# Setup weight-transpose handshake folded into the down-projection semaphores, with every wait on that pair renumbered

A Trainium2 kernel in raw Bass, reviewed for correctness before it was run.

## The reference

~~~python
import numpy as np
import jax
import jax.numpy as jnp
def _softmax(x, axis=-1):
    return jax.nn.softmax(x, axis=axis)
def _gelu(x):
    return jax.nn.gelu(x, approximate=True)
def _silu(x):
    return jax.nn.silu(x)
def _sigmoid(x):
    return jax.nn.sigmoid(x)
def _layernorm(x, axis=-1, eps=1e-05):
    m = jnp.mean(x, axis=axis, keepdims=True)
    v = jnp.var(x, axis=axis, keepdims=True)
    return (x - m) / jnp.sqrt(v + eps)
def _scatter_add(tgt, idx, src, axis=0):
    return tgt.at[idx].add(src)
def _segment_sum(src, seg, n):
    return jax.ops.segment_sum(src, seg, n)
kernel_name = 'mk_flamingo_gated_d1_seqx_r8_226d17'
def setup_inputs(seed: int=0):
    np.random.seed(seed)
    _w = jnp.asarray
    def _rec_inputs():
        import jax
        import jax.numpy as jnp
        _rk = jax.random.key(seed)
        x = -0.0003929 + 0.9999 * jax.random.normal(jax.random.fold_in(_rk, 1), (32, 128, 128), jnp.float32)
        _lenS = 128 - jax.random.randint(jax.random.fold_in(_rk, 7), (32,), 0, max(1, 128 // 4) + 1, jnp.int32)
        _lenS2 = 77 - jax.random.randint(jax.random.fold_in(_rk, 8), (32,), 0, max(1, 77 // 4) + 1, jnp.int32)
        _ctx_1024P = jax.random.normal(jax.random.fold_in(_rk, 11), (32, 16, 128), jnp.float32)
        _ctx_1024c = jax.random.dirichlet(jax.random.fold_in(_rk, 511), 0.3 * jnp.ones((16,), jnp.float32), (32, 77))
        _ctx_1024t = jnp.einsum('bsk,bkd->bsd', _ctx_1024c, _ctx_1024P)
        _ctx_1024t = _ctx_1024t * jax.lax.rsqrt(jnp.mean(jnp.square(_ctx_1024t)) + 1e-12) * 0.953939
        ctx_1024 = 2.81802e-05 + 1.00001 * (_ctx_1024t + 0.3 * jax.random.normal(jax.random.fold_in(_rk, 611), (32, 77, 128), jnp.float32))
        _g = jax.random.normal(jax.random.fold_in(_rk, 9001), (2, 1), jnp.float32)
        _g = jnp.sign(_g) * jnp.maximum(jnp.abs(_g), 1.0) + (_g == 0) * 1.0
        g_xattn = _g[0]
        g_ffn = _g[1]
        return (x, ctx_1024, g_xattn, g_ffn)
    x, ctx_1024, g_xattn, g_ffn = _rec_inputs()
    def _L0_xattn_setup():
        import jax, jax.numpy as jnp
        import numpy as np
        B, TQ, TV, H = (8, 256, 256, 128)
        LN_EPS = 1e-05
        key = jax.random.key(seed)
        k1, k2, k3, k4 = jax.random.split(key, 4)
        query = jax.random.normal(k1, (B, TQ, H), dtype=jnp.float32)
        value = jax.random.normal(k2, (B, TV, H), dtype=jnp.float32)
        bound = 1.0 / np.sqrt(2 * H)
        W = jax.random.uniform(k3, (H, 2 * H), minval=-bound, maxval=bound, dtype=jnp.float32)
        b = jax.random.uniform(k4, (H,), minval=-bound, maxval=bound, dtype=jnp.float32)
        gamma = jnp.ones((H,), dtype=jnp.float32)
        beta = jnp.zeros((H,), dtype=jnp.float32)
        return {'query': query, 'value': value, 'W': W, 'b': b, 'gamma': gamma, 'beta': beta}
    _L0_xattn_all = _L0_xattn_setup()
    _L0_xattn_in = {k: v for k, v in _L0_xattn_all.items() if k in ('W', 'b', 'gamma', 'beta')}
    del _L0_xattn_all
    def _L0_ffn_setup():
        import jax, jax.numpy as jnp
        import numpy as np
        B, S, H = (4, 256, 128)
        D = 256
        E = 8
        K = 2
        key = jax.random.key(seed)
        ks = jax.random.split(key, 8)
        w = lambda k, shape: jax.random.normal(k, shape, jnp.float32) * 0.02
        return {'hidden_states': jax.random.normal(ks[0], (B, S, H), jnp.float32), 'gate_w': w(ks[1], (H, E)), 'w_gate': w(ks[2], (E, H, D)), 'w_up': w(ks[3], (E, H, D)), 'w_down': w(ks[4], (E, D, H)), 'ws_gate': w(ks[5], (H, D)), 'ws_up': w(ks[6], (H, D)), 'ws_down': w(ks[7], (D, H))}
    _L0_ffn_all = _L0_ffn_setup()
    _L0_ffn_in = {k: v for k, v in _L0_ffn_all.items() if k in ('gate_w', 'w_gate', 'w_up', 'w_down', 'ws_gate', 'ws_up', 'ws_down')}
    del _L0_ffn_all
    return {'x': x, 'ctx_1024': ctx_1024, 'g_xattn': g_xattn, 'g_ffn': g_ffn, 'L0_xattn_W': _L0_xattn_in['W'], 'L0_xattn_b': _L0_xattn_in['b'], 'L0_xattn_gamma': _L0_xattn_in['gamma'], 'L0_xattn_beta': _L0_xattn_in['beta'], 'L0_ffn_gate_w': _L0_ffn_in['gate_w'], 'L0_ffn_w_gate': _L0_ffn_in['w_gate'], 'L0_ffn_w_up': _L0_ffn_in['w_up'], 'L0_ffn_w_down': _L0_ffn_in['w_down'], 'L0_ffn_ws_gate': _L0_ffn_in['ws_gate'], 'L0_ffn_ws_up': _L0_ffn_in['ws_up'], 'L0_ffn_ws_down': _L0_ffn_in['ws_down']}
def reference(x, ctx_1024, g_xattn, g_ffn, L0_xattn_W, L0_xattn_b, L0_xattn_gamma, L0_xattn_beta, L0_ffn_gate_w, L0_ffn_w_gate, L0_ffn_w_up, L0_ffn_w_down, L0_ffn_ws_gate, L0_ffn_ws_up, L0_ffn_ws_down):
    import jax
    import jax.numpy as jnp
    def _L0_xattn_ref(query, value, W, b, gamma, beta):
        import jax, jax.numpy as jnp
        import numpy as np
        B, TQ, TV, H = (8, 256, 256, 128)
        LN_EPS = 1e-05
        score = jnp.einsum('bqh,bvh->bqv', query, value)
        attn = jax.nn.softmax(score, axis=-1)
        context = jnp.einsum('bqv,bvh->bqh', attn, value)
        combined = jnp.concatenate((context, query), axis=2)
        proj = jnp.einsum('bqk,hk->bqh', combined, W) + b
        mean = jnp.mean(proj, axis=-1, keepdims=True)
        var = jnp.mean(jnp.square(proj - mean), axis=-1, keepdims=True)
        out = (proj - mean) * jax.lax.rsqrt(var + LN_EPS) * gamma + beta
        return out
    def _L0_ffn_ref(hidden_states, gate_w, w_gate, w_up, w_down, ws_gate, ws_up, ws_down):
        import jax, jax.numpy as jnp
        import numpy as np
        B, S, H = (4, 256, 128)
        D = 256
        E = 8
        K = 2
        b, s, h = hidden_states.shape
        x = hidden_states.reshape(-1, h)
        scores = jax.nn.softmax(x @ gate_w, axis=-1)
        topk_w, topk_idx = jax.lax.top_k(scores, K)
        topk_w = topk_w / (jnp.sum(topk_w, axis=-1, keepdims=True) + 1e-20)
        onehot = jax.nn.one_hot(topk_idx, E, dtype=x.dtype)
        w_per_expert = jnp.einsum('nke,nk->ne', onehot, topk_w)
        y = jnp.zeros_like(x)
        for e in range(E):
            hid = jax.nn.silu(x @ w_gate[e]) * (x @ w_up[e])
            y = y + w_per_expert[:, e:e + 1] * (hid @ w_down[e])
        shared = jax.nn.silu(x @ ws_gate) * (x @ ws_up) @ ws_down
        return (y + shared).reshape(b, s, h)
    x = x + jnp.tanh(g_xattn[0]) * _L0_xattn_ref(_layernorm(x, axis=-1), ctx_1024, L0_xattn_W, L0_xattn_b, L0_xattn_gamma, L0_xattn_beta)
    x = x + jnp.tanh(g_ffn[0]) * _L0_ffn_ref(_layernorm(x, axis=-1), L0_ffn_gate_w, L0_ffn_w_gate, L0_ffn_w_up, L0_ffn_w_down, L0_ffn_ws_gate, L0_ffn_ws_up, L0_ffn_ws_down)
    return x
_drawn_inputs = setup_inputs
def setup_inputs(seed=0):
    import zlib
    import numpy as np
    out = dict(_drawn_inputs(seed))
    spreads = {'L0_xattn_gamma': (1.0, 0.2), 'L0_xattn_beta': (0.0, 0.1)}
    factors = {'L0_ffn_gate_w': 8.0,
     'L0_ffn_w_gate': 8.0,
     'L0_ffn_w_up': 8.0,
     'L0_ffn_w_down': 8.0,
     'L0_ffn_ws_gate': 8.0,
     'L0_ffn_ws_up': 8.0,
     'L0_ffn_ws_down': 8.0}
    for name, (base, spread) in spreads.items():
        noise = np.random.default_rng([zlib.crc32(name.encode()), seed]).standard_normal(out[name].shape)
        drawn = base * np.exp(spread * noise) if base else spread * noise
        out[name] = jnp.asarray(drawn.astype(out[name].dtype))
    for name, factor in factors.items():
        out[name] = (out[name] * factor).astype(out[name].dtype)
    return out
~~~

## The kernel before

This version passed the check below.

~~~python
from contextlib import ExitStack
import concourse.bass as bass
from concourse import mybir
ALU = mybir.AluOpType
ACT = mybir.ActivationFunctionType
AX = mybir.AxisListType
F32 = mybir.dt.float32
F16 = mybir.dt.float16
P = 128
LN_EPS = 1e-5
TOPK_EPS = 1e-20
ACT_SCALE = 64.0
W_SCALE = 64.0
HID_SCALE = 4.0
def flamingo_gated_layer(nc, x, ctx_kv, g_xattn, g_ffn, W, b, gamma, beta,
                         gate_w, w_gate, w_up, w_down, ws_gate, ws_up, ws_down, out):
    B, S, H = x.shape
    V = ctx_kv.shape[1]
    E, _, D = w_gate.shape
    assert S == P and H == P and D == 2 * P
    T = 4
    G = B // T
    TH = T * H
    TV = T * V
    NE = E + 1
    C = D // P
    UNITS = C * NE
    NBUF = 3
    with ExitStack() as stack:
        def sb(name, shape, dt=F32):
            return stack.enter_context(nc.sbuf_tensor(name, shape, dt))
        def ps(name, shape):
            return stack.enter_context(nc.psum_tensor(name, shape, F32))
        def sem(name):
            return stack.enter_context(nc.semaphore(name))
        ident = sb("ident", [P, P])
        w_rows = sb("w_rows", [P, 2 * H])
        w_ctx_T = sb("w_ctx_T", [P, H])
        w_qry_T = sb("w_qry_T", [P, H])
        gain = sb("gain", [P, TH])
        shift = sb("shift", [P, TH])
        g_raw = sb("g_raw", [P, 2])
        g_tanh = sb("g_tanh", [P, 2])
        ffn_gain = sb("ffn_gain", [P, 1])
        first_code = sb("first_code", [P, T, E])
        w_f32 = sb("w_f32", [P, NE, 3, D])
        w_hi = sb("w_hi", [P, NE, 3, D], F16)
        w_lo = sb("w_lo", [P, NE, 3, D], F16)
        gw_f32 = sb("gw_f32", [P, E])
        gw_hi = sb("gw_hi", [P, E], F16)
        gw_lo = sb("gw_lo", [P, E], F16)
        x_all = sb("x_all", [P, B * H])
        hT_hi = sb("hT_hi", [P, B * S], F16)
        hT_lo = sb("hT_lo", [P, B * S], F16)
        ctx_in = sb("ctx_in", [V, T, H])
        stats = sb("stats", [P, T, 6])
        mean2 = sb("mean2", [P, T])
        mean = sb("mean", [P, T])
        half_diff = sb("half_diff", [P, T])
        sq_sum = sb("sq_sum", [P, T])
        var_eps = sb("var_eps", [P, T])
        rstd = sb("rstd", [P, T])
        minus_half = sb("minus_half", [P, T])
        xn = sb("xn", [P, TH])
        qT = sb("qT", [P, TH])
        cT = sb("cT", [P, TV])
        neg_max = sb("neg_max", [P, T])
        attn = sb("attn", [P, T, V])
        attn_sum = sb("attn_sum", [P, T])
        attn_rec = sb("attn_rec", [P, T])
        attnT = sb("attnT", [V + 1, TH])
        ctxW = sb("ctxW", [V + 1, TH])
        pn = sb("pn", [P, TH])
        pg = sb("pg", [P, TH])
        xs = sb("xs", [P, TH])
        x1 = sb("x1", [P, TH])
        hn = sb("hn", [P, TH])
        logit = sb("logit", [P, T, E])
        top = sb("top", [P, T])
        code = sb("code", [P, T, E])
        best = sb("best", [P, T])
        one1 = sb("one1", [P, T, E])
        logit2 = sb("logit2", [P, T, E])
        one2 = sb("one2", [P, T, E])
        picked = sb("picked", [P, T, E])
        below_top = sb("below_top", [P, T, E])
        expo = sb("expo", [P, T, E])
        chosen = sb("chosen", [P, T, E])
        sum_all = sb("sum_all", [P, T])
        sum_two = sb("sum_two", [P, T])
        weight = sb("weight", [P, T, E])
        silu = sb("silu", [P, C, TH])
        hid = sb("hid", [P, C, TH])
        hid_hi = sb("hid_hi", [P, NBUF, C, TH], F16)
        hid_lo = sb("hid_lo", [P, NBUF, C, TH], F16)
        gate_ps = [ps(f"gate_ps{c}", [P, TH]) for c in range(C)]
        up_ps = [ps(f"up_ps{c}", [P, TH]) for c in range(C)]
        y_ps = [ps(f"y_ps{i}", [P, TH]) for i in range(2)]
        bank_a = ps("bank_a", [P, 512])
        bank_b = ps("bank_b", [P, 512])
        x_in = sem("x_in")
        x_rest_in = sem("x_rest_in")
        ctx_landed = sem("ctx_landed")
        small_in = sem("small_in")
        w_chunks = [(0, 1), (1, 3), (3, 6), (6, 9)]
        w_in = [sem(f"w_in{i}") for i in range(len(w_chunks))]
        ident_ready = sem("ident_ready")
        consts_ready = sem("consts_ready")
        tanh_ready = sem("tanh_ready")
        gain_ready = sem("gain_ready")
        w_T_in_ps = sem("w_T_in_ps")
        w_T_ready = sem("w_T_ready")
        w_hi_ready = sem("w_hi_ready")
        w_lo_ready = sem("w_lo_ready")
        dve_step = sem("dve_step")
        pool_step = sem("pool_step")
        var_ready = sem("var_ready")
        rstd_ready = sem("rstd_ready")
        xn_ready = sem("xn_ready")
        xT_in_ps = sem("xT_in_ps")
        ctxT_in_ps = sem("ctxT_in_ps")
        qT_ready = sem("qT_ready")
        cT_ready = sem("cT_ready")
        score_in_ps = sem("score_in_ps")
        ctxW_in_ps = sem("ctxW_in_ps")
        max_ready = sem("max_ready")
        ctxW_ready = sem("ctxW_ready")
        exp_ready = sem("exp_ready")
        attn_ready = sem("attn_ready")
        attnT_in_ps = sem("attnT_in_ps")
        attnT_ready = sem("attnT_ready")
        proj_in_ps = sem("proj_in_ps")
        pn_ready = sem("pn_ready")
        x1_ready = sem("x1_ready")
        hn_ready = sem("hn_ready")
        hT_in_ps = sem("hT_in_ps")
        hT_hi_ready = sem("hT_hi_ready")
        hT_lo_ready = sem("hT_lo_ready")
        logit_in_ps = sem("logit_in_ps")
        logit_read = sem("logit_read")
        below_ready = sem("below_ready")
        expo_ready = sem("expo_ready")
        gate_in_ps = sem("gate_in_ps")
        up_in_ps = sem("up_in_ps")
        silu_ready = sem("silu_ready")
        hid_ready = sem("hid_ready")
        hid_hi_ready = sem("hid_hi_ready")
        hid_lo_ready = sem("hid_lo_ready")
        y_in_ps = sem("y_in_ps")
        y_added = sem("y_added")
        stored = sem("stored")
        x_d = x.rearrange("b p h -> p b h")
        out_d = out.rearrange("b p h -> p b h")
        ctx_d = ctx_kv.rearrange("b v h -> v b h")
        x_v = x_all[:, :].rearrange("p (b h) -> p b h", h=H)
        block = stack.enter_context(nc.Block())
        def tile_cols(t, n=H):
            return slice(t * n, (t + 1) * n)
        def parts(t, e):
            return w_hi[:, e, t, :], w_lo[:, e, t, :]
        @block.sync
        def _(sp):
            sp.dma_start(x_v[:, 0:T, :], x_d[:, 0:T, :]).then_inc(x_in, 16)
            sp.dma_start(ctx_in[:, :, :], ctx_d[:, 0:T, :]).then_inc(ctx_landed, 16)
            sp.dma_start(w_rows[:, :], W).then_inc(small_in, 16)
            sp.dma_start(g_raw[:, 0:1], g_xattn.partition_broadcast(P)).then_inc(small_in, 16)
            sp.dma_start(g_raw[:, 1:2], g_ffn.partition_broadcast(P)).then_inc(small_in, 16)
            sp.dma_start(gw_f32[:, :], gate_w).then_inc(small_in, 16)
            for t in range(T):
                sp.dma_start(gain[:, tile_cols(t)], gamma.partition_broadcast(P)).then_inc(small_in, 16)
                sp.dma_start(shift[:, tile_cols(t)], beta.partition_broadcast(P)).then_inc(small_in, 16)
                sp.dma_start(ctxW[V:V + 1, tile_cols(t)], b.unsqueeze(0)).then_inc(small_in, 16)
            sp.dma_start(x_v[:, T:B, :], x_d[:, T:B, :]).then_inc(x_rest_in, 16)
            def load_ctx(a):
                sp.wait_ge(ctxT_in_ps, a)
                sp.dma_start(ctx_in[:, :, :], ctx_d[:, bass.ts(a, T), :]).then_inc(ctx_landed, 16)
            def store(g):
                sp.wait_ge(y_added, NE * (g + 1))
                sp.dma_start(out_d[:, bass.ts(g, T), :], x_v[:, bass.ts(g, T), :]).then_inc(stored, 16)
            load_ctx(1)
            with sp.Fori(0, G - 2) as g:
                load_ctx(g + 2)
                store(g)
            store(G - 2)
            store(G - 1)
            sp.wait_ge(stored, 16 * G)
        @block.gpsimd
        def _(pool):
            pool.memset(ident[:, :], 0.0).then_inc(pool_step, 1)
            for e in range(E):
                last = pool.memset(first_code[:, :, e:e + 1], float(E - e))
            last.then_inc(consts_ready, 1)
            pool.memset(minus_half[:, :], -0.5).then_inc(consts_ready, 1)
            pool.memset(attnT[:, :], 1.0).then_inc(consts_ready, 1)
            pool.wait_ge(consts_ready, 3)
            pool.wait_ge(pool_step, 1)
            pool.affine_select(out=ident[:, :], in_=ident[:, :], compare_op=ALU.not_equal, fill=1.0,
                               base=0, pattern=[[-1, P]], channel_multiplier=1).then_inc(ident_ready, 1)
            def rstd_pow(a, n):
                pool.wait_ge(var_ready, 3 * a + n + 1)
                pool.tensor_tensor(rstd[:, :], var_eps[:, :], minus_half[:, :], ALU.pow).then_inc(rstd_ready, 1)
            def residual(a):
                k = 1 + 2 * a
                if isinstance(a, int) and a == 0:
                    pool.wait_ge(gain_ready, 2)
                    pool.wait_ge(x_in, 16)
                pool.tensor_tensor(xs[:, :], x_all[:, bass.ts(a, TH)], shift[:, :], ALU.add).then_inc(pool_step, 1)
                pool.wait_ge(pn_ready, a + 1)
                pool.tensor_tensor(pg[:, :], pn[:, :], gain[:, :], ALU.mult).then_inc(pool_step, 1)
                pool.wait_ge(pool_step, k + 2)
                if not (isinstance(a, int) and a == 0):
                    pool.wait_ge(y_added, NE * (a - 1) + 1)
                pool.tensor_tensor(x1[:, :], xs[:, :], pg[:, :], ALU.add).then_inc(x1_ready, 1)
            def hid_low(g, k, c):
                s = NE * g + k
                u = C * s + c
                pool.wait_ge(hid_hi_ready, u + 1)
                pool.tensor_tensor(hid_lo[:, k % NBUF, c, :], hid[:, c, :], hid_hi[:, k % NBUF, c, :],
                                   ALU.subtract).then_inc(hid_lo_ready, 1)
            rstd_pow(0, 0)
            rstd_pow(0, 1)
            residual(0)
            rstd_pow(0, 2)
            hid_low(0, 0, 0)
            def body(g, last=False):
                for k in range(1, NE if last else NE + 1):
                    hid_low(g, k - 1, 1)
                    if not last:
                        if k == 1:
                            rstd_pow(g + 1, 0)
                        if k == 5:
                            rstd_pow(g + 1, 1)
                        if k == 6:
                            residual(g + 1)
                        if k == 7:
                            rstd_pow(g + 1, 2)
                    hid_low(g, k, 0)
                if last:
                    hid_low(g, NE - 1, 1)
            pool.wait_ge(x_rest_in, 16)
            with pool.Fori(0, G - 1) as g:
                body(g)
            body(G - 1, last=True)
        @block.scalar
        def _(act):
            for n, (lo, hi) in enumerate(w_chunks):
                if lo == 0:
                    act.dma_start(w_f32[:, 0, 0, :], ws_gate).then_inc(w_in[n], 16)
                    act.dma_start(w_f32[:, 0, 1, :], ws_up).then_inc(w_in[n], 16)
                    act.dma_start(w_f32[:, 0, 2, :],
                                  ws_down.rearrange("(p c) h -> p (c h)", c=C)).then_inc(w_in[n], 16)
                else:
                    act.dma_start(w_f32[:, lo:hi, 0, :],
                                  w_gate[lo - 1:hi - 1].rearrange("e h d -> h e d")).then_inc(w_in[n], 16)
                    act.dma_start(w_f32[:, lo:hi, 1, :],
                                  w_up[lo - 1:hi - 1].rearrange("e h d -> h e d")).then_inc(w_in[n], 16)
                    act.dma_start(w_f32[:, lo:hi, 2, :],
                                  w_down[lo - 1:hi - 1].rearrange("e (p c) h -> p e (c h)", c=C)).then_inc(w_in[n], 16)
            act.wait_ge(small_in, 16 * (4 + 3 * T))
            act.activation(g_tanh[:, :], g_raw[:, :], ACT.Tanh).then_inc(tanh_ready, 1)
            def evac_T(a):
                act.wait_ge(xT_in_ps, a + 1)
                if not (isinstance(a, int) and a == 0):
                    act.wait_ge(proj_in_ps, a)
                act.copy(qT[:, :], bank_a[:, :]).then_inc(qT_ready, 1)
                act.wait_ge(ctxT_in_ps, a + 1)
                act.copy(cT[:, :], bank_b[:, 0:TV]).then_inc(cT_ready, 1)
            def softmax_exp(a):
                act.wait_ge(max_ready, a + 1)
                for t in range(T):
                    ins = act.activation(attn[:, t, :], bank_a[:, tile_cols(t, V)], ACT.Exp,
                                         bias=neg_max[:, t:t + 1], accum_out=attn_sum[:, t:t + 1])
                ins.then_inc(exp_ready, 1)
            def evac_attnT(a):
                act.wait_ge(attnT_in_ps, a + 1)
                if isinstance(a, int) and a == 0:
                    act.wait_ge(consts_ready, 3)
                act.copy(attnT[0:V, :], bank_a[0:V, :]).then_inc(attnT_ready, 1)
            def hT_high(a):
                act.wait_ge(hT_in_ps, a + 1)
                act.copy(hT_hi[:, bass.ts(a, TH)], bank_a[:, :]).then_inc(hT_hi_ready, 1)
            def route_exp(a):
                act.wait_ge(below_ready, a + 1)
                act.activation(expo[:, :, :], below_top[:, :, :], ACT.Exp).then_inc(expo_ready, 1)
            def silu_unit(g, k, c):
                s = NE * g + k
                u = C * s + c
                act.wait_ge(gate_in_ps, u + 1)
                if not isinstance(u, int):
                    act.wait_ge(hid_ready, u - 1)
                act.activation(silu[:, c, :], gate_ps[c][:, :], ACT.Silu,
                               scale=1.0 / (ACT_SCALE * W_SCALE)).then_inc(silu_ready, 1)
            def hid_high(g, k, c):
                s = NE * g + k
                u = C * s + c
                act.wait_ge(hid_ready, u + 1)
                if not isinstance(s, int) or s >= NBUF:
                    act.wait_ge(y_in_ps, NE * g + max(k - NBUF + 1, 0))
                act.copy(hid_hi[:, k % NBUF, c, :], hid[:, c, :]).then_inc(hid_hi_ready, 1)
            evac_T(0)
            act.wait_ge(w_in[0], 48)
            act.mul(w_hi[:, 0, :, :], w_f32[:, 0, :, :], W_SCALE).then_inc(w_hi_ready, 1)
            act.mul(gw_hi[:, :], gw_f32[:, :], W_SCALE).then_inc(w_hi_ready, 1)
            softmax_exp(0)
            evac_attnT(0)
            for n, (lo, hi) in enumerate(w_chunks[1:]):
                act.wait_ge(w_in[n + 1], 48)
                for e in range(lo, hi):
                    act.mul(w_hi[:, e, :, :], w_f32[:, e, :, :], W_SCALE).then_inc(w_hi_ready, 1)
            hT_high(0)
            route_exp(0)
            silu_unit(0, 0, 0)
            silu_unit(0, 0, 1)
            hid_high(0, 0, 0)
            def body(g, last=False):
                for k in range(1, NE if last else NE + 1):
                    silu_unit(g, k, 0)
                    hid_high(g, k - 1, 1)
                    if not last:
                        if k == 2:
                            evac_T(g + 1)
                        if k == 3:
                            softmax_exp(g + 1)
                        if k == 4:
                            evac_attnT(g + 1)
                        if k == 8:
                            hT_high(g + 1)
                    silu_unit(g, k, 1)
                    hid_high(g, k, 0)
                    if k == NE:
                        route_exp(g + 1)
                if last:
                    hid_high(g, NE - 1, 1)
            with act.Fori(0, G - 1) as g:
                body(g)
            body(G - 1, last=True)
        @block.vector
        def _(dve):
            chain = {"base": 0, "n": 0}
            def link(ins):
                chain["n"] += 1
                ins.then_inc(dve_step, 1)
                dve.wait_ge(dve_step, chain["base"] + chain["n"])
            def norm_stats(src, scale=1.0):
                for t in range(T):
                    ins = dve.bn_stats(stats[:, t, :], src(t))
                link(ins)
                m_even, m_odd = stats[:, :, 1], stats[:, :, 4]
                dve.tensor_tensor(mean2[:, :], m_even, m_odd, ALU.add)
                dve.tensor_tensor(half_diff[:, :], m_even, m_odd, ALU.subtract)
                link(dve.tensor_tensor(sq_sum[:, :], stats[:, :, 2], stats[:, :, 5], ALU.add))
                dve.tensor_scalar(mean[:, :], mean2[:, :], 0.5, None, ALU.mult)
                link(dve.tensor_tensor(half_diff[:, :], half_diff[:, :], half_diff[:, :], ALU.mult))
                link(dve.scalar_tensor_tensor(out=sq_sum[:, :], in0=half_diff[:, :], scalar=H / 4,
                                              in1=sq_sum[:, :], op0=ALU.mult, op1=ALU.add))
                dve.tensor_scalar(var_eps[:, :], sq_sum[:, :], 1.0 / (H * scale * scale),
                                  LN_EPS / (scale * scale), ALU.mult, ALU.add).then_inc(var_ready, 1)
            def normalise(dst, src):
                for t in range(T):
                    ins = dve.tensor_scalar(dst[:, tile_cols(t)], src(t), mean[:, t:t + 1],
                                            rstd[:, t:t + 1], ALU.subtract, ALU.mult)
                return ins
            def x_tile(a):
                return lambda t: x_all[:, bass.ds(a * TH + t * H, H)]
            def norm_x(a):
                dve.wait_ge(rstd_ready, 3 * a + 1)
                if not (isinstance(a, int) and a == 0):
                    dve.wait_ge(xT_in_ps, a)
                normalise(xn, x_tile(a)).then_inc(xn_ready, 1)
            def row_max(a):
                dve.wait_ge(score_in_ps, a + 1)
                dve.tensor_reduce(neg_max[:, :], bank_a[:, 0:TV].rearrange("p (t v) -> p t v", v=V),
                                  AX.X, ALU.max, negate=True).then_inc(max_ready, 1)
            def evac_ctxW(a):
                dve.wait_ge(ctxW_in_ps, a + 1)
                dve.tensor_copy(ctxW[0:V, :], bank_b[0:V, :]).then_inc(ctxW_ready, 1)
            def attn_div(a):
                dve.wait_ge(exp_ready, a + 1)
                link(dve.reciprocal(attn_rec[:, :], attn_sum[:, :]))
                for t in range(T):
                    ins = dve.tensor_scalar(attn[:, t, :], attn[:, t, :], attn_rec[:, t:t + 1], None, ALU.mult)
                ins.then_inc(attn_ready, 1)
            def proj_tile(t):
                return bank_b[:, tile_cols(t)]
            def x1_tile(t):
                return x1[:, tile_cols(t)]
            def stats_proj(a):
                dve.wait_ge(proj_in_ps, a + 1)
                norm_stats(proj_tile)
            def norm_proj(a):
                dve.wait_ge(rstd_ready, 3 * a + 2)
                normalise(pn, proj_tile).then_inc(pn_ready, 1)
            def stats_x1(a):
                dve.wait_ge(x1_ready, a + 1)
                norm_stats(x1_tile, ACT_SCALE)
            def norm_x1(a):
                dve.wait_ge(rstd_ready, 3 * a + 3)
                if not (isinstance(a, int) and a == 0):
                    dve.wait_ge(hT_in_ps, a)
                normalise(hn, x1_tile).then_inc(hn_ready, 1)
            def hT_low(a):
                dve.wait_ge(hT_hi_ready, a + 1)
                cols = bass.ts(a, TH)
                dve.tensor_tensor(hT_lo[:, cols], bank_a[:, :], hT_hi[:, cols],
                                  ALU.subtract).then_inc(hT_lo_ready, 1)
            def over(v):
                return v[:, :].unsqueeze(2).to_broadcast([P, T, E])
            def route_pick(a):
                dve.wait_ge(logit_in_ps, a + 1)
                dve.tensor_scalar(logit[:, :, :], bank_b[:, 0:T * E].rearrange("p (t e) -> p t e", e=E),
                                  1.0 / (ACT_SCALE * W_SCALE), None, ALU.mult).then_inc(logit_read, 1)
                dve.wait_ge(logit_read, a + 1)
                link(dve.tensor_reduce(top[:, :], logit[:, :, :], AX.X, ALU.max))
                dve.tensor_tensor(below_top[:, :, :], logit[:, :, :], over(top),
                                  ALU.subtract).then_inc(below_ready, 1)
                link(dve.tensor_tensor(code[:, :, :], logit[:, :, :], over(top), ALU.is_ge))
                link(dve.tensor_tensor(code[:, :, :], code[:, :, :], first_code[:, :, :], ALU.mult))
                link(dve.tensor_reduce(best[:, :], code[:, :, :], AX.X, ALU.max))
                link(dve.tensor_tensor(one1[:, :, :], first_code[:, :, :], over(best), ALU.is_equal))
                link(dve.scalar_tensor_tensor(out=logit2[:, :, :], in0=one1[:, :, :], scalar=-1e30,
                                              in1=logit[:, :, :], op0=ALU.mult, op1=ALU.add))
                link(dve.tensor_reduce(top[:, :], logit2[:, :, :], AX.X, ALU.max))
                link(dve.tensor_tensor(code[:, :, :], logit2[:, :, :], over(top), ALU.is_ge))
                link(dve.tensor_tensor(code[:, :, :], code[:, :, :], first_code[:, :, :], ALU.mult))
                link(dve.tensor_reduce(best[:, :], code[:, :, :], AX.X, ALU.max))
                link(dve.tensor_tensor(one2[:, :, :], first_code[:, :, :], over(best), ALU.is_equal))
                link(dve.tensor_tensor(picked[:, :, :], one1[:, :, :], one2[:, :, :], ALU.add))
            def route_weights(a):
                dve.wait_ge(expo_ready, a + 1)
                dve.tensor_reduce(sum_all[:, :], expo[:, :, :], AX.X, ALU.add)
                link(dve.tensor_tensor(chosen[:, :, :], expo[:, :, :], picked[:, :, :], ALU.mult))
                link(dve.tensor_reduce(sum_two[:, :], chosen[:, :, :], AX.X, ALU.add))
                link(dve.scalar_tensor_tensor(out=sum_two[:, :], in0=sum_all[:, :], scalar=TOPK_EPS,
                                              in1=sum_two[:, :], op0=ALU.mult, op1=ALU.add))
                link(dve.reciprocal(sum_two[:, :], sum_two[:, :]))
                link(dve.tensor_scalar(sum_two[:, :], sum_two[:, :], ffn_gain[:, 0:1], None, ALU.mult))
                link(dve.tensor_tensor(weight[:, :, :], chosen[:, :, :], over(sum_two), ALU.mult))
            def hid_unit(g, k, c):
                s = NE * g + k
                u = C * s + c
                dve.wait_ge(up_in_ps, u + 1)
                dve.wait_ge(silu_ready, u + 1)
                if not isinstance(u, int) or u >= C:
                    dve.wait_ge(hid_lo_ready, u - 1)
                dve.scalar_tensor_tensor(out=hid[:, c, :], in0=up_ps[c][:, :],
                                         scalar=HID_SCALE / (ACT_SCALE * W_SCALE), in1=silu[:, c, :],
                                         op0=ALU.mult, op1=ALU.mult).then_inc(hid_ready, 1)
            def add_y(g, k):
                s = NE * g + k
                dve.wait_ge(y_in_ps, s + 1)
                if not isinstance(s, int) or s > 0:
                    dve.wait_ge(y_added, s)
                if k == 0:
                    ins = dve.scalar_tensor_tensor(out=x_all[:, bass.ts(g, TH)], in0=y_ps[0][:, :],
                                                   scalar=ffn_gain[:, 0:1], in1=x1[:, :], op0=ALU.mult, op1=ALU.add)
                else:
                    for t in range(T):
                        xt = x_tile(g)(t)
                        ins = dve.scalar_tensor_tensor(out=xt, in0=y_ps[k % 2][:, tile_cols(t)],
                                                       scalar=weight[:, t, k - 1:k], in1=xt,
                                                       op0=ALU.mult, op1=ALU.add)
                ins.then_inc(y_added, 1)
            dve.wait_ge(x_in, 16)
            norm_stats(x_tile(0))
            norm_x(0)
            dve.wait_ge(tanh_ready, 1)
            dve.tensor_scalar(gain[:, :], gain[:, :], g_tanh[:, 0:1], None, ALU.mult).then_inc(gain_ready, 1)
            dve.tensor_scalar(shift[:, :], shift[:, :], g_tanh[:, 0:1], None, ALU.mult).then_inc(gain_ready, 1)
            link(dve.tensor_scalar(ffn_gain[:, :], g_tanh[:, 1:2], 1.0 / (HID_SCALE * W_SCALE), None, ALU.mult))
            dve.wait_ge(w_T_in_ps, 1)
            dve.tensor_copy(w_ctx_T[:, :], y_ps[0][:, 0:H])
            dve.tensor_copy(w_qry_T[:, :], y_ps[0][:, H:2 * H]).then_inc(w_T_ready, 1)
            def weight_low(dst, src, high, n):
                dve.wait_ge(w_hi_ready, n)
                return dve.scalar_tensor_tensor(out=dst, in0=src, scalar=W_SCALE, in1=high,
                                                op0=ALU.mult, op1=ALU.subtract)
            weight_low(w_lo[:, 0, :, :].rearrange("p a d -> p (a d)"), w_f32[:, 0, :, :].rearrange("p a d -> p (a d)"),
                       w_hi[:, 0, :, :].rearrange("p a d -> p (a d)"), 1).then_inc(w_lo_ready, 1)
            weight_low(gw_lo[:, :], gw_f32[:, :], gw_hi[:, :], 2).then_inc(w_lo_ready, 1)
            row_max(0)
            evac_ctxW(0)
            attn_div(0)
            stats_proj(0)
            norm_proj(0)
            stats_x1(0)
            norm_x1(0)
            for e in range(1, NE):
                weight_low(w_lo[:, e, :, :].rearrange("p a d -> p (a d)"),
                           w_f32[:, e, :, :].rearrange("p a d -> p (a d)"),
                           w_hi[:, e, :, :].rearrange("p a d -> p (a d)"), 2 + e).then_inc(w_lo_ready, 1)
            hT_low(0)
            route_pick(0)
            dve.wait_ge(x_rest_in, 16)
            hid_unit(0, 0, 0)
            hid_unit(0, 0, 1)
            def body(g, last=False):
                for k in range(1, NE if last else NE + 1):
                    if k == 1:
                        route_weights(g)
                    hid_unit(g, k, 0)
                    if not last:
                        if k == 1:
                            norm_stats(x_tile(g + 1))
                        if k == 3:
                            row_max(g + 1)
                            evac_ctxW(g + 1)
                        if k == 4:
                            attn_div(g + 1)
                        if k == 5:
                            stats_proj(g + 1)
                        if k == 7:
                            stats_x1(g + 1)
                        if k == 8:
                            hT_low(g + 1)
                    hid_unit(g, k, 1)
                    if not last:
                        if k == 1:
                            norm_x(g + 1)
                        if k == 5:
                            norm_proj(g + 1)
                        if k == 7:
                            norm_x1(g + 1)
                    add_y(g, k - 1)
                    if k == NE:
                        route_pick(g + 1)
                if last:
                    add_y(g, NE - 1)
            before = chain["n"]
            per_body = 31
            with dve.Fori(0, G - 1) as g:
                chain["base"], chain["n"] = before + g * per_body, 0
                body(g)
                assert chain["n"] == per_body, chain["n"]
            chain["base"], chain["n"] = before + (G - 1) * per_body, 0
            body(G - 1, last=True)
        @block.tensor
        def _(pe):
            def transpose_in(a):
                pe.wait_ge(xn_ready, a + 1)
                if not (isinstance(a, int) and a == 0):
                    pe.wait_ge(hT_lo_ready, a)
                for t in range(T):
                    ins = pe.transpose(bank_a[:, tile_cols(t)], xn[:, tile_cols(t)], ident[:, :])
                ins.then_inc(xT_in_ps, 1)
                pe.wait_ge(ctx_landed, 16 * (a + 1))
                if not (isinstance(a, int) and a == 0):
                    pe.wait_ge(logit_read, a)
                for t in range(T):
                    ins = pe.transpose(bank_b[:, tile_cols(t, V)], ctx_in[:, t, :], ident[0:V, 0:V])
                ins.then_inc(ctxT_in_ps, 1)
            def scores(a):
                pe.wait_ge(qT_ready, a + 1)
                pe.wait_ge(cT_ready, a + 1)
                for t in range(T):
                    ins = pe.matmul(bank_a[:, tile_cols(t, V)], qT[:, tile_cols(t)], cT[:, tile_cols(t, V)],
                                    start=True, stop=True)
                ins.then_inc(score_in_ps, 1)
                for t in range(T):
                    ins = pe.matmul(bank_b[0:V, tile_cols(t)], cT[:, tile_cols(t, V)], w_ctx_T[:, :],
                                    start=True, stop=True)
                ins.then_inc(ctxW_in_ps, 1)
            def transpose_attn(a):
                pe.wait_ge(attn_ready, a + 1)
                for t in range(T):
                    ins = pe.transpose(bank_a[0:V, tile_cols(t)], attn[:, t, :], ident[:, :])
                ins.then_inc(attnT_in_ps, 1)
            def project(a):
                pe.wait_ge(attnT_ready, a + 1)
                pe.wait_ge(ctxW_ready, a + 1)
                for t in range(T):
                    pe.matmul(bank_b[:, tile_cols(t)], attnT[:, tile_cols(t)], ctxW[:, tile_cols(t)],
                              start=True, stop=False)
                    ins = pe.matmul(bank_b[:, tile_cols(t)], qT[:, tile_cols(t)], w_qry_T[:, :],
                                    start=False, stop=True)
                ins.then_inc(proj_in_ps, 1)
            def transpose_h(a):
                pe.wait_ge(hn_ready, a + 1)
                for t in range(T):
                    ins = pe.transpose(bank_a[:, tile_cols(t)], hn[:, tile_cols(t)], ident[:, :])
                ins.then_inc(hT_in_ps, 1)
            def route_logits(a):
                pe.wait_ge(hT_lo_ready, a + 1)
                for t in range(T):
                    cols = bass.ds(a * TH + t * S, S)
                    o = bank_b[:, tile_cols(t, E)]
                    pe.matmul(o, hT_hi[:, cols], gw_hi[:, :], start=True, stop=False)
                    pe.matmul(o, hT_hi[:, cols], gw_lo[:, :], start=False, stop=False)
                    ins = pe.matmul(o, hT_lo[:, cols], gw_hi[:, :], start=False, stop=True)
                ins.then_inc(logit_in_ps, 1)
            def gate_up(g, k, c):
                s = NE * g + k
                u = C * s + c
                cols = bass.ts(g + 1 if k == NE else g, TH)
                if k == NE and c == 0:
                    pe.wait_ge(hT_lo_ready, g + 2)
                e = k % NE
                for part, bank, free, done in ((0, gate_ps[c], silu_ready, gate_in_ps),
                                               (1, up_ps[c], hid_ready, up_in_ps)):
                    wh, wl = parts(part, e)
                    if not isinstance(u, int) or u >= C:
                        pe.wait_ge(free, u - 1)
                    pe.matmul(bank[:, :], wh[:, c:D:C], hT_hi[:, cols], start=True, stop=False)
                    pe.matmul(bank[:, :], wh[:, c:D:C], hT_lo[:, cols], start=False, stop=False)
                    pe.matmul(bank[:, :], wl[:, c:D:C], hT_hi[:, cols], start=False,
                              stop=True).then_inc(done, 1)
            def down(g, k):
                s = NE * g + k
                wh, wl = parts(2, k)
                o = y_ps[k % 2]
                pe.wait_ge(hid_lo_ready, C * (s + 1))
                if k == 0:
                    if not isinstance(s, int):
                        pe.wait_ge(y_added, s)
                elif not isinstance(s, int) or s >= 2:
                    pe.wait_ge(y_added, s - 1)
                for t in range(T):
                    for c in range(C):
                        hh = hid_hi[:, k % NBUF, c, tile_cols(t)]
                        hl = hid_lo[:, k % NBUF, c, tile_cols(t)]
                        pe.matmul(o[:, tile_cols(t)], hh, wh[:, tile_cols(c, P)], start=(c == 0), stop=False)
                        pe.matmul(o[:, tile_cols(t)], hh, wl[:, tile_cols(c, P)], start=False, stop=False)
                        ins = pe.matmul(o[:, tile_cols(t)], hl, wh[:, tile_cols(c, P)], start=False,
                                        stop=(c == C - 1))
                ins.then_inc(y_in_ps, 1)
            pe.wait_ge(ident_ready, 1)
            pe.wait_ge(small_in, 16 * (4 + 3 * T))
            pe.transpose(y_ps[0][:, 0:H], w_rows[:, 0:H], ident[:, :])
            pe.transpose(y_ps[0][:, H:2 * H], w_rows[:, H:2 * H], ident[:, :]).then_inc(w_T_in_ps, 1)
            transpose_in(0)
            pe.wait_ge(w_T_ready, 1)
            scores(0)
            transpose_attn(0)
            project(0)
            transpose_h(0)
            pe.wait_ge(w_lo_ready, 1 + NE)
            route_logits(0)
            gate_up(0, 0, 0)
            gate_up(0, 0, 1)
            def body(g, last=False):
                for k in range(1, NE if last else NE + 1):
                    gate_up(g, k, 0)
                    if not last:
                        if k == 2:
                            transpose_in(g + 1)
                        if k == 3:
                            scores(g + 1)
                        if k == 4:
                            transpose_attn(g + 1)
                        if k == 5:
                            project(g + 1)
                        if k == 8:
                            transpose_h(g + 1)
                        if k == 9:
                            route_logits(g + 1)
                    gate_up(g, k, 1)
                    down(g, k - 1)
                if last:
                    down(g, NE - 1)
            with pe.Fori(0, G - 1) as g:
                body(g)
            body(G - 1, last=True)
_INS = ["x", "ctx_1024", "g_xattn", "g_ffn", "L0_xattn_W", "L0_xattn_b", "L0_xattn_gamma", "L0_xattn_beta",
        "L0_ffn_gate_w", "L0_ffn_w_gate", "L0_ffn_w_up", "L0_ffn_w_down", "L0_ffn_ws_gate", "L0_ffn_ws_up",
        "L0_ffn_ws_down"]
def kernel(**inputs):
    import numpy as _np
    import concourse.bacc as _bacc
    from concourse import mybir as _mybir
    from concourse.bass_utils import run_bass_kernel_spmd as _run
    nc = _bacc.Bacc("TRN2", target_bir_lowering=False, num_devices=1)
    arrays, args = {}, []
    for name in _INS:
        a = _np.ascontiguousarray(inputs[name])
        arrays[f"in_{name}"] = a
        args.append(nc.dram_tensor(f"in_{name}", a.shape, _mybir.dt.from_np(a.dtype), kind="ExternalInput").ap())
    shape = inputs["x"].shape
    args.append(nc.dram_tensor("out_0", shape, _mybir.dt.float32, kind="ExternalOutput").ap())
    flamingo_gated_layer(nc, *args)
    r = _run(nc, [arrays], core_ids=[0])
    return r.results[0]["out_0"]
~~~

## The change

The one-time transpose of W uses bank `y_ps[0]`, which the expert down-projection later reuses, so its handshake is the same kind of produce and consume event as any later trip. The change drops `w_T_in_ps` and `w_T_ready`. PE's setup transpose becomes the first increment of `y_in_ps`, and DVE's copy out of the bank becomes the first increment of `y_added`. Every steady-state wait on the two semaphores moves up by one, and the special cases for the first steps in `add_y` and `down` are removed.

~~~diff
--- before.py
+++ after.py
@@ -107,10 +107,8 @@
         ident_ready = sem("ident_ready")
         consts_ready = sem("consts_ready")
         tanh_ready = sem("tanh_ready")
         gain_ready = sem("gain_ready")
-        w_T_in_ps = sem("w_T_in_ps")
-        w_T_ready = sem("w_T_ready")
         w_hi_ready = sem("w_hi_ready")
         w_lo_ready = sem("w_lo_ready")
         dve_step = sem("dve_step")
         pool_step = sem("pool_step")
@@ -174,9 +172,9 @@
             def load_ctx(a):
                 sp.wait_ge(ctxT_in_ps, a)
                 sp.dma_start(ctx_in[:, :, :], ctx_d[:, bass.ts(a, T), :]).then_inc(ctx_landed, 16)
             def store(g):
-                sp.wait_ge(y_added, NE * (g + 1))
+                sp.wait_ge(y_added, 1 + NE * (g + 1))
                 sp.dma_start(out_d[:, bass.ts(g, T), :], x_v[:, bass.ts(g, T), :]).then_inc(stored, 16)
             load_ctx(1)
             with sp.Fori(0, G - 2) as g:
                 load_ctx(g + 2)
@@ -208,9 +206,9 @@
                 pool.wait_ge(pn_ready, a + 1)
                 pool.tensor_tensor(pg[:, :], pn[:, :], gain[:, :], ALU.mult).then_inc(pool_step, 1)
                 pool.wait_ge(pool_step, k + 2)
                 if not (isinstance(a, int) and a == 0):
-                    pool.wait_ge(y_added, NE * (a - 1) + 1)
+                    pool.wait_ge(y_added, 1 + NE * (a - 1) + 1)
                 pool.tensor_tensor(x1[:, :], xs[:, :], pg[:, :], ALU.add).then_inc(x1_ready, 1)
             def hid_low(g, k, c):
                 s = NE * g + k
                 u = C * s + c
@@ -294,9 +292,9 @@
                 s = NE * g + k
                 u = C * s + c
                 act.wait_ge(hid_ready, u + 1)
                 if not isinstance(s, int) or s >= NBUF:
-                    act.wait_ge(y_in_ps, NE * g + max(k - NBUF + 1, 0))
+                    act.wait_ge(y_in_ps, 1 + NE * g + max(k - NBUF + 1, 0))
                 act.copy(hid_hi[:, k % NBUF, c, :], hid[:, c, :]).then_inc(hid_hi_ready, 1)
             evac_T(0)
             act.wait_ge(w_in[0], 48)
             act.mul(w_hi[:, 0, :, :], w_f32[:, 0, :, :], W_SCALE).then_inc(w_hi_ready, 1)
@@ -446,11 +444,10 @@
                                          scalar=HID_SCALE / (ACT_SCALE * W_SCALE), in1=silu[:, c, :],
                                          op0=ALU.mult, op1=ALU.mult).then_inc(hid_ready, 1)
             def add_y(g, k):
                 s = NE * g + k
-                dve.wait_ge(y_in_ps, s + 1)
-                if not isinstance(s, int) or s > 0:
-                    dve.wait_ge(y_added, s)
+                dve.wait_ge(y_in_ps, 1 + s + 1)
+                dve.wait_ge(y_added, 1 + s)
                 if k == 0:
                     ins = dve.scalar_tensor_tensor(out=x_all[:, bass.ts(g, TH)], in0=y_ps[0][:, :],
                                                    scalar=ffn_gain[:, 0:1], in1=x1[:, :], op0=ALU.mult, op1=ALU.add)
                 else:
@@ -466,11 +463,11 @@
             dve.wait_ge(tanh_ready, 1)
             dve.tensor_scalar(gain[:, :], gain[:, :], g_tanh[:, 0:1], None, ALU.mult).then_inc(gain_ready, 1)
             dve.tensor_scalar(shift[:, :], shift[:, :], g_tanh[:, 0:1], None, ALU.mult).then_inc(gain_ready, 1)
             link(dve.tensor_scalar(ffn_gain[:, :], g_tanh[:, 1:2], 1.0 / (HID_SCALE * W_SCALE), None, ALU.mult))
-            dve.wait_ge(w_T_in_ps, 1)
+            dve.wait_ge(y_in_ps, 1)
             dve.tensor_copy(w_ctx_T[:, :], y_ps[0][:, 0:H])
-            dve.tensor_copy(w_qry_T[:, :], y_ps[0][:, H:2 * H]).then_inc(w_T_ready, 1)
+            dve.tensor_copy(w_qry_T[:, :], y_ps[0][:, H:2 * H]).then_inc(y_added, 1)
             def weight_low(dst, src, high, n):
                 dve.wait_ge(w_hi_ready, n)
                 return dve.scalar_tensor_tensor(out=dst, in0=src, scalar=W_SCALE, in1=high,
                                                 op0=ALU.mult, op1=ALU.subtract)
@@ -607,13 +604,9 @@
                 s = NE * g + k
                 wh, wl = parts(2, k)
                 o = y_ps[k % 2]
                 pe.wait_ge(hid_lo_ready, C * (s + 1))
-                if k == 0:
-                    if not isinstance(s, int):
-                        pe.wait_ge(y_added, s)
-                elif not isinstance(s, int) or s >= 2:
-                    pe.wait_ge(y_added, s - 1)
+                pe.wait_ge(y_added, 1 + (s if k == 0 else s - 1))
                 for t in range(T):
                     for c in range(C):
                         hh = hid_hi[:, k % NBUF, c, tile_cols(t)]
                         hl = hid_lo[:, k % NBUF, c, tile_cols(t)]
@@ -624,11 +617,11 @@
                 ins.then_inc(y_in_ps, 1)
             pe.wait_ge(ident_ready, 1)
             pe.wait_ge(small_in, 16 * (4 + 3 * T))
             pe.transpose(y_ps[0][:, 0:H], w_rows[:, 0:H], ident[:, :])
-            pe.transpose(y_ps[0][:, H:2 * H], w_rows[:, H:2 * H], ident[:, :]).then_inc(w_T_in_ps, 1)
+            pe.transpose(y_ps[0][:, H:2 * H], w_rows[:, H:2 * H], ident[:, :]).then_inc(y_in_ps, 1)
             transpose_in(0)
-            pe.wait_ge(w_T_ready, 1)
+            pe.wait_ge(y_added, 1)
             scores(0)
             transpose_attn(0)
             project(0)
             transpose_h(0)
~~~

## The check

The check is the build for the chip, then a run in the instruction-level simulator with its race detector on. The run must end, and the outputs must be finite and agree with the reference within bounds. The ways it can end:

A. it passes
B. a data race: two accesses to the same memory (SBUF, PSUM or DRAM) that nothing orders, a PSUM bank conflict among them
C. a semaphore race: a wait that different increments can meet, or an increment or clear that is not ordered with a wait and can change what the wait sees
D. deadlock or hang: instructions wait on each other for ever, whether the build finds the cycle, the simulator stops, or the run times out
E. NaN or inf turns up in an output or on the way
F. wrong values: finite, but they differ from the reference by more than the check allows
G. a read of memory that was never written or still holds another tile's data, or an access out of bounds
H. the build refuses the kernel: no space, an operand or instruction that the hardware rules do not allow, or a check of the builder such as low-precision accumulation
I. the chip stops the program with an error

## The review, before the run

The diff changes only semaphore bookkeeping. Operands, shapes, dtypes, access patterns and arithmetic are untouched, so the questions are the new counts, who increments, and whether any wait was left at the old numbering.

**Who increments.** `y_in_ps` is incremented only by PE: once after the second W transpose, then once per `down`. `y_added` is incremented only by DVE: once by the `w_qry_T` copy, then once per `add_y`. Each semaphore has a single in-order producer, so no wait can be met by increments in different orders. The setup increment always comes first. DVE waits `y_in_ps` ≥ 1 before its copy, and PE waits `y_added` ≥ 1 before `scores(0)`, which precedes every `down`.

**Totals.** G = 8 and NE = 9, so there are 72 steps and both semaphores end at 73. The last `store(G - 1)` waits `1 + 9*8 = 73`, which is reached. `store(0)` waits 10, meaning setup plus nine adds.

**Waits on `y_added`.**
- `store`: `1 + NE * (g + 1)`, the old value plus one.
- `residual`: `1 + NE * (a - 1) + 1`. For a = 1 this is 2, setup plus `add_y(0,0)`, the last reader of the old `x1`. Correct.
- `add_y`: `1 + s`. For s = 0 it is 1, met by DVE's own earlier copy. For later s it means all earlier adds have landed, so the read-modify-write chain on `x_all` stays ordered.
- `down`: `1 + (s if k == 0 else s - 1)`. NE is odd, so k = 8 and the next k = 0 share `y_ps[0]`. At s = 9 the wait is 10, so adds 0..8 are done. At s = 10 (bank 1, last used at s = 7) it is 10, which is enough. At s = 2 it is 2, so `add_y(0,0)` has released bank 0. At s = 0 and s = 1 it is 1, already true when PE arrives.
- PE's setup wait of 1 before `scores(0)` can only be met by the W copy, because `add_y(0,0)` comes far later in DVE's stream.

**Waits on `y_in_ps`.**
- DVE setup: 1, the transpose of W.
- `add_y`: `1 + s + 1`, setup plus s + 1 downs.
- `hid_high`: `1 + NE * g + max(k - NBUF + 1, 0)`. The slot k % 3 was last read by `down` at s − 3, so s − 2 downs plus the setup are needed. At k = 3 the wait is 1 + 9g + 1 = 1 + (s − 2). At k = 9 it is 1 + 9g + 7 = 1 + (s − 2). At k = 0, 1, 2 it is that or stronger. In trip g = 0 it is 1, which PE gave during setup.

No other line in the kernel names either semaphore, and no reference to the deleted names remains.

**Reuse of `y_ps[0]`.** PE transposes, DVE reads, then PE's `down(0,0)` overwrites. PE's wait for `y_added` ≥ 1 orders the overwrite after both copies, since the first copy precedes the incrementing one on DVE. The same wait covers `w_ctx_T` and `w_qry_T` for `scores(0)` and `project(0)`.

**Deadlock.** Increments and thresholds move together, so the steady-state dependency graph is the old one. The setup edges PE→DVE→PE are the old ones under new names. The waits that are new at the first steps are all for value 1, met before the loops begin.

**Build.** Wait expressions such as `1 + NE * g` need integer-plus-expression, already used in `k = 1 + 2 * a`. Two semaphores are freed. `per_body = 31` still holds, because none of the changed lines calls `link`.

**Numerics and uninitialised reads.** Nothing is altered, and the prior version passed.

The place that deserves the least trust is `down`, where the integer guards were removed and the same-bank pair k = 8 then k = 0 needs the stronger count. It works out at s = 0, 1, 2, 9 and 10, and at the final step s = 71, which waits 71 where 73 is the total.

Chances: A 95%, B 1%, C 2%, D 1%, E 0.2%, F 0.4%, G 0.1%, H 0.2%, I 0.1%.

Forecast: A

## The result

The version passed the check.

## Which parts matter

Each of these was run through the same check:

- the change without its part at lines 212 to 298 (from `pool.wait_ge(y_added, NE * (a - 1) + 1)`) of the kernel before: passed the check
- the change without its part at lines 450 to 452 (from `dve.wait_ge(y_in_ps, s + 1)`) of the kernel before: failed with a data race ("PsumBankConflict: PSUM bank conflict (core 0): DVE READ(y_ps0) and the earlier PE WRITE(y_ps0) both use PSUM bank 4, partitions 0-31, and nothing orders them: the earlier instruction is PE instruction #94 and engine DVE is only synchronized with PE instructions through #70. Two engines may not access one 2048-byte PSUM bank within the same 32-partition quadrant at the same time, reads included and whether or not their bytes overlap (here partitions 0-127 on PE and 0-127 on DVE): the bank is one single-ported RAM per partition and the hardware does not ar")

## Why

The change holds because each of the two semaphores has a single producer, and every threshold on the pair rose with the one extra setup increment. PE alone raises `y_in_ps`: once after the W transposes, then once per `down`. DVE alone raises `y_added`: once with the `w_qry_T` copy, then once per `add_y`. With 8 groups of 9 steps both end at 73, which is what `store(G - 1)` waits for.

**The place shown to carry weight is `add_y`.** DVE may read `y_ps[k % 2]` only after `down` for the same step. `dve.wait_ge(y_in_ps, 1 + s + 1)` says so: the setup increment plus s + 1 downs.

The run that kept the old lines there decides it, because it failed with the PSUM bank conflict on `y_ps0`. Under the new numbering, `y_in_ps` ≥ s + 1 asks for only s downs. At s = 0 the setup transpose alone meets it.

The message can be counted out. Count PE's transposes and matmuls from one:

| PE work | instructions | running total |
|---|---|---|
| W transposes | 2 | 2 |
| `transpose_in` | 8 | 10 |
| `scores` | 8 | 18 |
| `transpose_attn` | 4 | 22 |
| `project` | 8 | 30 |
| `transpose_h` | 4 | 34 |
| `route_logits` | 12 | 46 |
| four `gate_up` calls | 24 | 70 |
| `down(0, 0)` | 24 | 94 |

So #70 ends `gate_up(0, 1, 1)`, the last thing DVE has waited for, through `up_in_ps` in `hid_unit(0, 1, 1)`. #94 ends `down(0, 0)`. Nothing else covers those 24 matmuls.

**`residual` and `hid_high` are backed twice.** The run that kept both old waits passed, and the code gives a reason for each.

- In `residual(g + 1)`, Pool first waits `pn_ready`. DVE raises it in `norm_proj` at k = 5, after `add_y(g, 0)`, the last reader of the old `x1`. By then `add_y(g, 1)` has also waited on `y_added` for that step.
- In `hid_high`, ACT first waits `hid_ready` for step s. DVE reaches that unit only after `add_y` of step s − 2, which waited for its own `down`. The reader of the reused slot, `down` at s − 3, is therefore finished.

**`down` looks backed too.** `pe.wait_ge(hid_lo_ready, C * (s + 1))` leads back through Pool and ACT to `hid_unit` of step s, which DVE issues after `add_y` of step s − 2. At k = 0 the bank's last reader is the previous group's k = 8. That case is closed by `route_exp`: ACT waits `below_ready` before the next group's `hid_high(g, 0, 1)`, and DVE raises it after `add_y(g - 1, 8)`. The version before took no `y_added` wait at s = 63, since s is a Python integer there, and it passed. Old counts in the new `down` were not run.

**`store` has no visible backing.** SP's other waits ahead of a store are on `ctxT_in_ps` and do not cover `add_y(g, 8)`. The old `NE * (g + 1)` would have let the store read `x_all` during the last add. Not run.

The evidence does not separate the two waits at lines 212 and 298, which were left out together, nor the two in `add_y`, though the message there points at `y_in_ps`. It does not test `store`, `down` or the setup lines alone.

## On a chip

No chip run is shown. The PSUM page of the Trainium skill says that a bank conflict between engines is not arbitrated and gives an error status with wrong data, so on a chip the order would again rest on these waits. The race detector found none missing, but it says nothing of time gained or lost.

## The review in hindsight

The forecast was right. The deciding step was the count over single-producer semaphores, with "`add_y`: `1 + s + 1`, setup plus s + 1 downs" as the line that the failed run shows to be essential.

The runs shown do not bear out the ranking. The review gave its least trust to `down`, where "the same-bank pair k = 8 then k = 0 needs the stronger count". It did not ask what else orders that pair. The version before skips the `y_added` wait at s = 63 and passed, and the path through `route_exp`, `hid_high` and `hid_low` orders the two.

Likewise the waits in `residual` and `hid_high` were counted rightly, without asking what else guards those accesses. The `y_in_ps` wait of `add_y` got one short line, although the latest PE work that DVE's other waits cover, through `up_in_ps`, stops just before `down` begins. Comparing the PE order `gate_up(g, k, 1)` then `down(g, k - 1)` with the DVE order `hid_unit(g, k, 1)` then `add_y(g, k - 1)` would have shown this.

## What to carry to other kernels

When a setup event is folded into a running semaphore, check that one engine makes all its increments, each on a compute instruction, with the setup one first, then find every earlier wait on that semaphore on every engine and raise each by what the setup adds. A wait left at the old number can be met one event early: here, keeping the old lines in `add_y` left nothing to order DVE's read of a PSUM bank after PE's writes to it.

Then ask of each wait what else orders the same two accesses. A stale count may pass where another semaphore chain covers it, as it did for `residual` and `hid_high`, so a pass does not prove that count right.
